# A change to a kernel

A Trainium2 kernel in raw Bass. Each change is traced through the code before it is run; then its result is given, and at the end why.

## The inputs

From the reference program:

~~~python
kernel_name = 'mk_hybrid_d2_jaxref_r8_c39de5'
~~~

The reference program's inputs, by name, type and shape:

~~~text
L0_attn_a_x: float32 [1, 2048, 128]
L0_attn_a_qkv_w: float32 [384, 128]
L0_attn_a_qkv_b: float32 [384]
L0_attn_a_out_w: float32 [128, 128]
L0_attn_a_out_b: float32 [128]
L0_attn_b_wq: float32 [128, 128]
L0_attn_b_bq: float32 [128]
L0_attn_b_wk: float32 [32, 128]
L0_attn_b_bk: float32 [32]
L0_attn_b_wv: float32 [32, 128]
L0_attn_b_bv: float32 [32]
L0_attn_b_wo: float32 [128, 128]
L0_attn_b_bo: float32 [128]
L0_ffn_Wq: float32 [128, 512]
L0_ffn_Wk: float32 [128, 512]
L0_ffn_Wv: float32 [128, 512]
L0_ffn_Wqa: float32 [128, 64]
L0_ffn_Wqb: float32 [64, 512]
L0_ffn_Wka: float32 [128, 64]
L0_ffn_Wkb: float32 [64, 512]
L0_ffn_Wg1a: float32 [128, 16]
L0_ffn_Wg1b: float32 [16, 512]
L0_ffn_bg1: float32 [512]
L0_ffn_Wg2a: float32 [128, 16]
L0_ffn_Wg2b: float32 [16, 512]
L0_ffn_bg2: float32 [512]
L0_ffn_We: float32 [128, 4]
L0_ffn_Wga: float32 [128, 64]
L0_ffn_Wgb: float32 [64, 512]
L0_ffn_norm_w: float32 [64]
L0_ffn_Wo: float32 [512, 128]
L1_attn_a_in_proj_w: float32 [128, 512]
L1_attn_a_conv_w: float32 [256, 1, 4]
L1_attn_a_conv_b: float32 [256]
L1_attn_a_x_proj_w: float32 [256, 40]
L1_attn_a_dt_proj_w: float32 [8, 256]
L1_attn_a_dt_proj_b: float32 [256]
L1_attn_a_A_log: float32 [256, 16]
L1_attn_a_Dparam: float32 [256]
L1_attn_a_out_proj_w: float32 [256, 128]
L1_attn_b_p20_decay_log: float32 [64]
L1_attn_b_p20_theta: float32 [64]
L1_attn_b_ctrl_W: float32 [128, 544]
L1_attn_b_ctrl_b: float32 [544]
L1_attn_b_p20c_W: float32 [128, 384]
L1_attn_b_qconv_w: float32 [128, 4]
L1_attn_b_kconv_w: float32 [128, 4]
L1_attn_b_vconv_w: float32 [128, 4]
L1_attn_b_mnorm_scale: float32 [8]
L1_attn_b_vnorm_scale: float32 [128]
L1_attn_b_ramp_logit: float32 [128]
L1_attn_b_out_W: float32 [256, 128]
L1_attn_b_out_b: float32 [128]
L1_ffn_gate_w: float32 [8, 128]
L1_ffn_gate_bias: float32 [8]
L1_ffn_w1: float32 [8, 128, 128]
L1_ffn_w3: float32 [8, 128, 128]
L1_ffn_w2: float32 [8, 128, 128]
L1_ffn_sw1: float32 [256, 128]
L1_ffn_sw3: float32 [256, 128]
L1_ffn_sw2: float32 [128, 256]
~~~

## The kernel

This version passes the check below. Parts that the changes do not touch are left out, as marked.

~~~python
import math
from contextlib import ExitStack
import concourse.bass as bass
from concourse import mybir
F32 = mybir.dt.float32
BF16 = mybir.dt.bfloat16
ALU = mybir.AluOpType
ACT = mybir.ActivationFunctionType
AX = mybir.AxisListType
N = 2048
D = 128
NT = N // 128
NB = N // 512
# ... lines 14 to 18 left out
    def inc(self):
        self.made += 1
        return self.sem, self.step
# ... lines 22 to 24 left out
    def wait_ge(self, signal, n):
        if n > 0 and self.past.get(signal, 0) < n:
            self.past[signal] = n
            if n > signal.given:
                self.engine.wait_ge(signal.sem, (n - signal.given) * signal.step)
class Context:
# ... lines 31 to 50 left out
    def keep_busy(self, bank, n):
        for _ in range(n):
            self.nc.tensor.matmul(bank, self.ident_bf[:, :], self.ident_bf[:, :].unsqueeze(1).broadcast_to([128, 4, 128]), start=True, stop=True)
# ... lines 54 to 69 left out
class LayerNorm:
    def __init__(self, g, mem, banks, x_in=(), pool_from=NB, first=0, ready=None, unread=None, space=None):
# ... lines 72 to 82 left out
        self.counted, self.deviations, self.turned, self.copied, self.scaled = self.signals
# ... lines 84 to 101 left out
    def apply(self, b):
        if b < self.first:
            return
        g = self.g
        on_pool = b >= self.pool_from
        queue, engine, scaled = (g.pool, g.nc.gpsimd, self.scaled_on_pool) if on_pool else (g.dve, g.nc.vector, self.scaled)
        queue.wait_ge(self.deviations, 2 * b + 2)
        for t in range(4 * b, 4 * b + 4):
            engine.tensor_scalar(self.xn[:, t, :], g.x_tok[:, t, :], self.mv[:, t, 0:1], self.rstd[:, t:t + 1], ALU.subtract, ALU.mult).then_inc(*scaled.inc())
    def deviation(self, b):
        if b < self.first:
            return
        g, r = self.g, self.rstd[:, 4 * b:4 * b + 4]
        g.act.wait_ge(self.counted, 2 * b + 2)
        g.nc.scalar.activation(r, self.mv[:, 4 * b:4 * b + 4, 1], ACT.Ln, bias=g.eps_ln[:, :]).then_inc(*self.deviations.inc())
        g.act.wait_ge(self.deviations, 2 * b + 1)
        g.nc.scalar.activation(r, r, ACT.Exp, scale=-0.5).then_inc(*self.deviations.inc())
    def turn(self, b):
        if b < self.first:
            return
        g = self.g
        for t in range(4 * b, 4 * b + 4):
            if b >= self.pool_from:
                g.pe.wait_ge(self.scaled_on_pool, t + 1 - 4 * self.pool_from)
            else:
                g.pe.wait_ge(self.scaled, t + 1)
            i = g.nc.tensor.transpose(self.banks[b][:, tile(t % 4)], self.xn[:, t, :], g.ident[:, :])
        i.then_inc(*self.turned.inc())
    def copy(self, b):
        if b < self.first:
            return
        g = self.g
        g.act.wait_ge(self.turned, b + 1)
        if self.unread:
            g.act.wait_ge(*self.unread(b))
        g.nc.scalar.copy(g.xnT[:, blk(b)], self.banks[b][:, :]).then_inc(*self.copied.inc())
def layer_norm_T(g, first=0):
    with ExitStack() as mem:
        norm = LayerNorm(g, mem, g.ps[0:NB], first=first)
        for b in range(NB):
            norm.statistics(b)
            if b > 0:
                norm.apply(b - 1)
            norm.deviation(b)
            if b > 0:
                norm.turn(b - 1)
                norm.copy(b - 1)
        norm.apply(NB - 1)
        norm.turn(NB - 1)
# ... lines 151 to 153 left out
class Ring:
    def __init__(self, banks, uses, readers, after=None):
        self.banks, self.uses, self.readers, self.after = banks, uses, readers, after
        self.at = {use: i for i, use in enumerate(uses)}
    def bank(self, u, t):
        return self.banks[self.at[u, t] % len(self.banks)]
    def read_out(self, i):
        u, t = self.uses[i]
        signal, per, first = self.readers[u]
        return signal, per * t + first
    def before(self, u, t):
# ... lines 165 to 167 left out
        return self.after.last(i + len(self.banks)) if self.after else (self.read_out(0)[0], 0)
    def last(self, k):
        return self.read_out(max(i for i in range(len(self.uses)) if i % len(self.banks) == k))
# ... lines 171 to 185 left out
def attention(g, w, weights_in, x_in=(), beside=None):
    nc, pe, dve, act, pool, sp = g.nc, g.pe, g.dve, g.act, g.pool, g.sp
    with ExitStack() as mem:
        norm = LayerNorm(g, mem, g.ps[4:8], x_in)
# ... lines 190 to 230 left out
        uses = []
        for n in steps:
            uses += [("exp", n, x) for x in range(2) if 0 <= n < UNITS_ALL]
            uses += [("turn", s, 0) for s in range(STAGES) if n == turn_at(s)]
        at = {use: i for i, use in enumerate(uses)}
        def bank(*use):
            return Eb[at[use] % 3]
        def bank_read(*use):
            i = at[use] - 3
            if i < 0:
                return (bias_made, 1) if i == -3 else (v_copied, NB)
            what, n, x = uses[i]
            return (exped, 2 * n + x + 1) if what == "exp" else (max_copied, n + 1)
# ... lines 244 to 250 left out
        def on_pe():
# ... lines 252 to 290 left out
            def scores(m, x):
                s, u = m // STAGE, m % STAGE
                p, t, b = s // NB, 4 * (s % NB) + u // NB, u % NB
                if p == 0:
                    pe.wait_ge(chosen_copied, b + 2)
                else:
                    pe.wait_ge(load_k[p % 2], 6 * ((p + 1) // 2))
                if p > 0:
                    pe.wait_ge(load_q[p % 2], 6 * ((p + 1) // 2))
                elif s > 0:
                    pe.wait_ge(chosen_copied, LATE_UNIT + s)
                pe.wait_ge(maxed, m - 1)
                nc.tensor.matmul(Mb[m % 2][:, blk(x)], Q[p % 2][half_of(x, ROWS), tile(t)], K[p % 2][half_of(x, ROWS), blk(b)], start=True, stop=True).then_inc(*scored.inc())
            def scores_T(n, x):
# ... lines 305 to 307 left out
                pe.wait_ge(*bank_read("exp", n, x))
                nc.tensor.matmul(bank("exp", n, x)[:, :], K[p % 2][half_of(x, ROWS + PARTS), tile(t)], Q[p % 2][half_of(x, ROWS + PARTS), blk(j)],
                                 start=True, stop=True).then_inc(*scored_T.inc())
            def turn_max(s):
                pe.wait_ge(max_split, 4 * (s + 1))
                pe.wait_ge(*bank_read("turn", s, 0))
                nc.tensor.matmul(bank("turn", s, 0)[0:8 * PARTS, 0:128], nparts[:, :, :, :].rearrange("p x r t -> p (x r t)"), g.ident_bf[:, :],
# ... lines 315 to 348 left out
            def project(j, c):
                if j == LAST:
                    pe.wait_ge(evacuated, STAGES)
                    g.keep_busy(PVb, (4, 6)[c])
# ... lines 353 to 357 left out
            g.keep_busy(PVb, 9)
            norm.turn(0)
            g.keep_busy(PVb, 3)
            norm.turn(1)
            project_unit(0)
            norm.turn(2)
            project_unit(1)
            norm.turn(3)
# ... lines 366 to 371 left out
            for n in steps:
# ... lines 373 to 375 left out
                if m < UNITS_ALL:
                    scores(m, 1)
                if 0 <= n < UNITS_ALL:
                    scores_T(n, 1)
                if m < UNITS_ALL:
                    scores(m, 0)
# ... lines 382 to 412 left out
        def on_dve():
# ... lines 414 to 426 left out
            norm.apply(0)
            norm.statistics(2)
            norm.apply(1)
            norm.statistics(3)
            norm.apply(2)
            split_rest(0)
            norm.apply(3)
# ... lines 434 to 481 left out
        def on_act():
# ... lines 483 to 513 left out
            norm.deviation(0)
            norm.deviation(1)
            norm.copy(0)
            norm.deviation(2)
            norm.copy(1)
            cut_high(0)
            norm.deviation(3)
# ... lines 521 to 540 left out
            def exponential(n, x):
                act.wait_ge(valued, 2 * ((n - RING) // 2 + 1))
                act.wait_ge(scored_T, 2 * n + x + 1)
                nc.scalar.activation(PT[:, n % RING, x, :], bank("exp", n, x)[:, :], ACT.Exp, scale=float(HD) ** -0.5).then_inc(*exped.inc())
            def copy_max(s):
# ... lines 546 to 548 left out
                nc.scalar.copy(nrows[:, :], bank("turn", s, 0)[0:8 * PARTS, 0:128]).then_inc(*max_copied.inc())
# ... lines 550 to 625 left out
        def on_sp():
# ... lines 627 to 637 left out
            def load_keys(loaded, p):
                for x in range(2):
                    h, r = 2 * p + x, 64 * x
                    for rows, parts in ((slice(r, r + 24), 3), (slice(r + 24, r + 40), 2), (slice(r + 40, r + 48), 1)):
                        nc.sync.dma_start(K[p % 2][rows, :], ks[0:parts, bass.ts(h, HD), :]).then_inc(*loaded.inc())
# ... lines 643 to 673 left out
        on_sp()
        on_pe()
        on_dve()
        on_act()
        g.rest(x_added)
        g.close(early, dmas, main, late, norm.signals, beside.signals if beside else ())
FH, DK = 8, 64
NEXP = 4
KD = FH * DK
ST = 1 + NEXP
# ... lines 684 to 693 stand in the diff
    with ExitStack() as mem:
        sb = lambda n, s, d=F32: mem.enter_context(nc.sbuf_tensor(f"{n}{g.uid()}", s, d))
        a1T, a2T = sb("low_rank_qk", [128, N]), sb("low_rank_gates", [128, N])
        ones_at, maskT = sb("bias_rows", [128, 1]), sb("expert_maskT", [NEXP, N])
        maskR = sb("expert_mask_rows", [128, N], BF16)
        selR = sb("expert_select", [128, NEXP, 128], BF16)
        head_ones = sb("head_ones", [128, 2, DK])
        mask, prob = sb("expert_mask", [128, NT, NEXP]), sb("expert_prob", [128, NT, NEXP])
        rw, rws, et = sb("expert_weight", [128, NT]), sb("expert_weight_scaled", [128, NT]), sb("expert_tmp", [128, NT])
        half, half_dense = sb("half_mask", [128, NT, NEXP, 8]), sb("half_dense", [128, 4, 8])
# ... lines 704 to 706 left out
        cum_s = sb("same_expert_cum", [128, NT, 128])
# ... lines 708 to 713 left out
        gk, ab = two("log_decay", [128, 2, KD]), sb("abs_logit", [128, 2, KD])
        eg, en = sb("exp_cum", [128, 2, KD]), sb("exp_neg_cum", [128, 2, KD])
# ... lines 716 to 727 left out
        Abank, Obank, Dbank = g.ps[3:5], g.ps[5:7], g.ps[7]
        logits = Dbank[:, 0:EARLY * NEXP].rearrange("p (t e) -> p t e", e=NEXP)
        turned_halves = Dbank[:, 256:512].rearrange("p (r s x) -> p r s x", r=4, x=8)[:, :, 8 - ST:8, :]
        norm = LayerNorm(g, mem, None, first=normed)
        zeroed, constants, masks_begun, rows_begun = s_zero = g.signals("states_zeroed constants masks_begun rows_begun")
        s_front = g.signals("low_made low_copied gates_low gates_copied logits_made routed logits_exped mask_turned mask_copied same_made same_masked rows_made")
        low_made, low_copied, gates_low, gates_copied, logits_made, routed, logits_exped, mask_turned, mask_copied, same_made, same_masked, rows_made = s_front
        s_gate = g.signals("gate_projected gate_exped gate_logged gate_sigmoid gate_made")
        gate_projected, gate_exped, gate_logged, gate_sigmoid, gate_made = s_gate
        s_gates = g.signals("gate_logits abs_made gate_exp gate_log gates_made cums_made exp_cums halves_made halves_exped halves_turned second_kept")
        gate_logits, abs_made, gate_exp, gate_log, gates_made, cums_made, exp_cums, halves_made, halves_exped, halves_turned, second_kept = s_gates
        s_keys = g.signals("v_made v_copied v_masked k_low k_steps k_exped k_made k_decayed q_low q_kept q_expert q_made q_dense")
        v_made, v_copied, v_masked, k_low, k_steps, k_exped, k_made, k_decayed, q_low, q_kept, q_expert, q_made, q_dense = s_keys
# ... lines 741 to 744 left out
        s_end = g.signals("squared gated sums_made sums_log rms_made normalised projected x_added")
        squared, gated, sums_made, sums_log, rms_made, normalised, projected, x_added = s_end
        readers = dict(g0=(gates_made, 2, 1), g1=(gates_made, 2, 2), v=(v_copied, 1, 1), klow=(k_steps, 7, 2), rs=(sums_log, 1, 1), gp=(gate_made, 1, 1),
                       cum0=(exp_cums, 2, 1), cum1=(exp_cums, 2, 2), rows=(halves_exped, 1, 1), out=(x_added, 1, 1), kvd=(state_added, 3, 0), k1=(k_decayed, 1, 1),
                       q2=(q_kept, 1, 1), tk1=(k1T, 1, 1), q1=(q_dense, 1, 1), tk0=(k0T, 1, 1), tq1=(q1T, 1, 1), tq0=(q0T, 1, 1),
                       turned=(norm.copied, 1, 1), low=(low_copied, 1, 1), glow=(gates_copied, 1, 1), mask=(mask_copied, 1, 1), same=(same_masked, 1, 1),
                       logit=(routed, 2, ROUTED_FIRST))
        uses = []
        for t in range(NT):
            tile_uses = [(u, t + USES_AHEAD.get(u, 1)) for u in TILE_USES if t + USES_AHEAD.get(u, 1) < NT]
# ... lines 755 to 762 stand in the diff
        ring = Ring(g.ps[0:3], uses, readers, entry)
        part = lambda u, t: entry if (u, t) in entry.at else ring
        bank, bank_read = lambda u, t: part(u, t).bank(u, t), lambda u, t: part(u, t).before(u, t)
        norm.banks = [bank("turned", b) for b in range(NB)]
        gate_bank = lambda t: entry.bank("gp", 0) if t == 0 else Dbank
        first_logits = lambda b: logits[:, 0:EARLY, :] if b == 0 else bank("logit", b)[:, 0:4 * NEXP].rearrange("p (t e) -> p t e", e=NEXP)
        unused = next(k for k in range(3) if ring.banks[k] is not bank("rs", NT - 1) and ring.banks[k] is not bank("out", NT - 1))
        def on_pool():
            nc.gpsimd.memset(ones_at[:, :], 0.0).then_inc(*constants.inc())
            pool.wait_ge(constants, 1)
# ... lines 773 to 833 left out
        def on_pe():
            def low_gates(b):
                pe.wait_ge(norm.copied, b + 1)
                pe.wait_ge(*bank_read("glow", b))
                nc.tensor.matmul(bank("glow", b)[0:113, :], w["Wa"][:, 128:241], g.xnT[:, blk(b)], start=True, stop=True).then_inc(*gates_low.inc())
            def low_rank(b):
                pe.wait_ge(*bank_read("low", b))
                nc.tensor.matmul(bank("low", b)[:, :], w["Wa"][:, 0:128], g.xnT[:, blk(b)], start=True, stop=True).then_inc(*low_made.inc())
            def route(b):
                if b > 0:
                    pe.wait_ge(*bank_read("logit", b))
# ... lines 845 to 847 left out
            def turn(b):
                pe.wait_ge(*bank_read("turned", b))
                norm.turn(b)
# ... lines 851 to 862 left out
            def gate_project(t):
                if t == 0:
                    pe.wait_ge(*entry.before("gp", 0))
                else:
                    pe.wait_ge(q_masked, t)
                pe.wait_ge(gates_copied, t // 4 + 1)
                for r in range(4):
                    i = nc.tensor.matmul(gate_bank(t)[:, tile(r)], w["Wc"][0:64, tile(r)], a2T[0:64, tile(t)], start=True, stop=True)
                i.then_inc(*gate_projected.inc())
            def gate_logit(t, k):
                u, r = f"g{k}", 64 + 32 * k
                pe.wait_ge(gates_copied, t // 4 + 1)
                pe.wait_ge(*bank_read(u, t))
                nc.tensor.matmul(bank(u, t)[:, :], a2T[r:r + 17, tile(t)], w["Wc"][r:r + 17, :], start=True, stop=True).then_inc(*gate_logits.inc())
            def values(t):
                pe.wait_ge(*bank_read("v", t))
                nc.tensor.matmul(bank("v", t)[:, :], g.xnT[:, tile(t)], w["Wp"][:, 1024:1536], start=True, stop=True).then_inc(*v_made.inc())
            def low_keys(t):
# ... lines 881 to 895 stand in the diff
                    for k, lhs in ((0, half_dense[:, :, :]), (1, half[:, t, :, :])):
                        i = nc.tensor.matmul(bank("rows", t)[64 * r + 32 * k:64 * r + 32 * k + 32, 0:KD // 2], lhs.rearrange("p s x -> p (s x)"),
                                             every_other(gk[t % 2][:, k, :], r), start=True, stop=True)
                i.then_inc(*halves_made.inc())
            def turn_halves(t):
                pe.wait_ge(halves_exped, t + 1)
                pe.wait_ge(second_kept, t)
                pe.wait_ge(q_masked, t)
                pe.wait_ge(gate_made, t + 1 if t else 0)
                for c in range(2):
                    i = nc.tensor.transpose(Dbank[:, 256 + 128 * c:384 + 128 * c], eh_rows[:, tile(c)], g.ident[:, :])
                i.then_inc(*halves_turned.inc())
            def keys(t):
                pe.wait_ge(*bank_read("k1", t))
                nc.tensor.matmul(bank("k1", t)[:, :], g.xnT[:, tile(t)], w["Wp"][:, 512:1024], start=True, stop=True).then_inc(*k_made.inc())
            def low_queries(t):
                pe.wait_ge(*bank_read("q2", t))
                nc.tensor.matmul(bank("q2", t)[:, :], a1T[0:64, tile(t)], w["Wb"][0:64, :], start=True, stop=True).then_inc(*q_low.inc())
            def queries(t):
                pe.wait_ge(*bank_read("q1", t))
                nc.tensor.matmul(bank("q1", t)[:, :], g.xnT[:, tile(t)], w["Wp"][:, 0:512], start=True, stop=True).then_inc(*q_made.inc())
            def turn_heads(u, t, src, k):
                pe.wait_ge(*bank_read(u, t))
# ... lines 919 to 921 left out
            def turn_k1(t):
                pe.wait_ge(k_steps, 7 * t + 7)
                turn_heads("tk1", t, kg[t % 2], 1).then_inc(*k1_turned.inc())
# ... lines 925 to 927 left out
            def turn_q1(t):
                pe.wait_ge(q_expert, t + 1)
                turn_heads("tq1", t, qg, 1).then_inc(*q1_turned.inc())
            def turn_q0(t):
                pe.wait_ge(q_dense, t + 1)
                turn_heads("tq0", t, qg, 0).then_inc(*q0_turned.inc())
            def scores(t, k):
                q = t % 2
                pe.wait_ge((k0T, k1T)[k], t + 1)
                pe.wait_ge((q0T, q1T)[k], t + 1)
                for y in range(4):
                    for x in range(2):
                        if t == 0 and y == 0 and k == 0:
                            pe.wait_ge(*entry.last(3 + x))
                        if k == 0:
                            pe.wait_ge(state_added, 3 * (t - 1) + x + 1)
                        else:
                            pe.wait_ge(scores_masked, 4 * t + x + 1)
                        i = nc.tensor.matmul(Abank[x][:, tile(y)], kT[q][half_of(x), k, y, :], qT[q][half_of(x), k, y, :], start=True, stop=True)
                        if y == 3:
                            i.then_inc(*scored.inc())
            def spread_experts(t):
# ... lines 950 to 952 left out
                for e in range(NEXP):
                    i = nc.tensor.matmul(Dbank[:, tile(e)], selR[:, e, :], maskR[:, tile(t)], start=True, stop=True)
# ... lines 955 to 987 left out
            def update_dense(t):
                pe.wait_ge(*bank_read("kvd", t + 1))
# ... lines 990 to 992 left out
            def sum_squares(t):
                pe.wait_ge(squared, t + 1)
                pe.wait_ge(*bank_read("rs", t))
                nc.tensor.matmul(bank("rs", t)[:, :], head_ones[:, :, :].rearrange("p x e -> p (x e)"), flat(o_q), start=True, stop=True).then_inc(*sums_made.inc())
            def project(t):
                pe.wait_ge(normalised, t + 1)
                pe.wait_ge(*bank_read("out", t))
# ... lines 1000 to 1003 left out
            g.keep_busy(Dbank, 9)
            turn(0)
            g.keep_busy(Dbank, 2)
            low_gates(0)
            route(0)
            low_rank(0)
            gate_logit(0, 0)
            gate_logit(0, 1)
            low_keys(0)
            low_queries(0)
            turn_mask(entry, 0)
# ... lines 1015 to 1029 stand in the diff
            for t in range(NT):
# ... lines 1031 to 1041 stand in the diff
                    gate_project(t + 1)
                if t + 2 < NT:
                    gate_logit(t + 2, 0)
                    gate_logit(t + 2, 1)
                inter(t)
                if not after:
                    pe.wait_ge(*ring.last(unused))
                    g.keep_busy(ring.banks[unused], 15)
                intra(t)
                if after:
                    update(t, 0)
                    update(t, 1)
                    update_dense(t)
                    keys(t + 1)
                    queries(t + 1)
                if not after:
                    g.keep_busy(ring.banks[unused], 5)
                sum_squares(t)
                if not after:
                    g.keep_busy(ring.banks[unused], 8)
                if after:
                    turn_k0(t + 1)
                    turn_q0(t + 1)
# ... lines 1065 to 1073 stand in the diff
                if t in LATE_MASKS:
                    same_expert(ring, LATE_MASKS[t])
                if t == LATE_BLOCKS:
                    for b in range(1, NB):
                        low_gates(b)
                        low_rank(b)
                        route(b)
        def on_dve():
            def highest_logit(b):
                r, done = slice(4 * b, 4 * b + 4), 0 if b == 0 else ROUTED_FIRST + 2 * b - 2
# ... lines 1084 to 1112 left out
            def mask_same(r, b):
# ... lines 1114 to 1116 left out
                nc.vector.tensor_tensor(cum_s[:, 4 * b:4 * b + 4, :], same, four(g.cum[:, :]), ALU.mult)
                nc.vector.tensor_tensor(tri_s[:, 4 * b:4 * b + 4, :], same, four(g.tri[:, :]), ALU.mult).then_inc(*same_masked.inc())
            def weigh_gate(t):
                dve.wait_ge(gate_sigmoid, t + 1)
                dve.wait_ge(gated, t - 1)
                nc.vector.scalar_tensor_tensor(flat(gate[t % 2]), gate_bank(t)[:, :], w["norm"], sg[:, :], ALU.mult, ALU.mult).then_inc(*gate_made.inc())
            def finish_gates(t):
                for k in range(2):
                    dve.wait_ge(gate_log, t + 1)
                    dve.wait_ge(halves_made, t - 1)
                    nc.vector.scalar_tensor_tensor(gk[t % 2][:, k, :], bank(f"g{k}", t)[:, :], 0.0, ab[:, k, :], ALU.min, ALU.subtract).then_inc(*gates_made.inc())
# ... lines 1128 to 1135 left out
            def normalise_keys(t):
# ... lines 1137 to 1147 left out
                dve.wait_ge(exp_cums, 2 * t + 2)
                nc.vector.tensor_tensor(k[:, 1, :], k[:, 1, :], en[:, 1, :], ALU.mult).then_inc(*k_steps.inc())
            def decay_keys(t):
                dve.wait_ge(k_made, t + 1)
                dve.wait_ge(exp_cums, 2 * t + 1)
                dve.wait_ge(kv_dense, t - 1)
                nc.vector.tensor_tensor(kg[t % 2][:, 0, :], bank("k1", t)[:, :], en[:, 0, :], ALU.mult).then_inc(*k_decayed.inc())
            def expert_queries(t):
                dve.wait_ge(q_kept, t + 1)
                dve.wait_ge(exp_cums, 2 * t + 2)
                nc.vector.tensor_tensor(qg[:, 1, :], qg[:, 1, :], eg[:, 1, :], ALU.mult).then_inc(*q_expert.inc())
            def dense_queries(t):
                dve.wait_ge(q_made, t + 1)
                dve.wait_ge(q0_turned, t)
                nc.vector.scalar_tensor_tensor(qg[:, 0, :], bank("q1", t)[:, :], DK ** -0.5, eg[:, 0, :], ALU.mult, ALU.mult).then_inc(*q_dense.inc())
# ... lines 1163 to 1176 left out
            def mask_queries(t):
# ... lines 1178 to 1180 left out
                nc.vector.tensor_tensor(qm[:, :, :, :], qT[t % 2][:, 1, :, :].unsqueeze(1).broadcast_to([128, NEXP, 4, 128]),
                                        Dbank[:, :].rearrange("p (e t) -> p e t", e=NEXP).unsqueeze(2).broadcast_to([128, NEXP, 4, 128]), ALU.mult).then_inc(*q_masked.inc())
# ... lines 1183 to 1198 left out
            norm.statistics(0)
            norm.apply(0)
            norm.statistics(1)
            highest_logit(0)
            choose_experts(0, first)
            norm.statistics(2)
            subtract_max(0)
            finish_gates(0)
            mask_same(entry, 0)
            normalise_keys(0)
# ... lines 1209 to 1215 stand in the diff
            for t in range(NT):
# ... lines 1217 to 1228 stand in the diff
                    expert_queries(t + 1)
                if t + 2 < NT:
                    finish_gates(t + 2)
                if after:
                    add_state(t, 0)
                    add_state(t, 1)
                    add_state_dense(t)
# ... lines 1236 to 1242 stand in the diff
                if t == LATE_BLOCKS:
                    for b in range(1, NB):
                        highest_logit(b)
                    choose_experts(1, others)
                if t in LATE_MASKS:
                    mask_same(ring, LATE_MASKS[t])
        def on_act():
            def copy_low_gates(b):
                act.wait_ge(gates_low, b + 1)
                act.wait_ge(constants, 3)
# ... lines 1253 to 1256 left out
            def exp_logits(k, r):
                act.wait_ge(routed, 2 if k == 0 else ROUTED_FIRST + 6)
                nc.scalar.activation(prob[:, r, :], prob[:, r, :], ACT.Exp).then_inc(*logits_exped.inc())
# ... lines 1260 to 1262 left out
            def sigmoid(t):
                act.wait_ge(gate_projected, t + 1)
                act.wait_ge(gate_made, t)
                nc.scalar.activation(sg[:, :], gate_bank(t)[:, :], ACT.Exp, scale=-1.0).then_inc(*gate_exped.inc())
# ... lines 1267 to 1269 left out
                nc.scalar.activation(sg[:, :], sg[:, :], ACT.Exp, scale=-1.0).then_inc(*gate_sigmoid.inc())
            def gate_magnitude(t):
                for k in range(2):
                    act.wait_ge(gate_logits, 2 * t + k + 1)
                    act.wait_ge(gates_made, 2 * t)
                    nc.scalar.activation(ab[:, k, :], bank(f"g{k}", t)[:, :], ACT.Abs).then_inc(*abs_made.inc())
            def softplus(t):
                act.wait_ge(abs_made, 2 * t + 2)
                nc.scalar.activation(ab[:, :, :], ab[:, :, :], ACT.Exp, scale=-1.0).then_inc(*gate_exp.inc())
                act.wait_ge(gate_exp, t + 1)
                nc.scalar.activation(ab[:, :, :], ab[:, :, :], ACT.Ln, bias=1.0).then_inc(*gate_log.inc())
            def copy_values(t):
                act.wait_ge(v_made, t + 1)
                act.wait_ge(kv_dense, t - 1)
                nc.scalar.copy(v_t[t % 2][:, :, :].rearrange("p h e -> p (h e)"), bank("v", t)[:, :]).then_inc(*v_copied.inc())
            def keep_queries(t):
                act.wait_ge(q_low, t + 1)
                act.wait_ge(q1_turned, t)
                act.wait_ge(routed, 7 if t < EARLY else ROUTED)
                nc.scalar.activation(qg[:, 1, :], bank("q2", t)[:, :], ACT.Copy, scale=rws[:, t:t + 1]).then_inc(*q_kept.inc())
# ... lines 1290 to 1301 stand in the diff
                nc.scalar.activation(eh_rows[:, :], bank("rows", t)[:, 0:KD // 2], ACT.Exp, scale=1 / 16.0).then_inc(*halves_exped.inc())
            def copy_k1T(t):
                act.wait_ge(k1_turned, t + 1)
                nc.scalar.copy(kT[t % 2][:, 1, :, :].rearrange("p r t -> p (r t)"), bank("tk1", t)[:, :]).then_inc(*k1T.inc())
            def copy_q1T(t):
                act.wait_ge(q1_turned, t + 1)
                nc.scalar.copy(qT[t % 2][:, 1, :, :].rearrange("p r t -> p (r t)"), bank("tq1", t)[:, :]).then_inc(*q1T.inc())
            def copy_k0T(t):
                act.wait_ge(k0_turned, t + 1)
                nc.scalar.copy(kT[t % 2][:, 0, :, :].rearrange("p r t -> p (r t)"), bank("tk0", t)[:, :]).then_inc(*k0T.inc())
# ... lines 1312 to 1323 left out
            def rms(t):
                act.wait_ge(sums_made, t + 1)
                nc.scalar.activation(flat(o_q), bank("rs", t)[:, :], ACT.Ln, bias=g.eps_ln[:, :], scale=1.0 / DK).then_inc(*sums_log.inc())
                act.wait_ge(sums_log, t + 1)
                nc.scalar.activation(flat(o_q), flat(o_q), ACT.Exp, scale=-0.5).then_inc(*rms_made.inc())
            first, others = slice(0, EARLY), slice(EARLY, NT)
            norm.deviation(0)
            norm.copy(0)
            copy_low_gates(0)
            exp_logits(0, first)
            copy_low_rank(0)
            gate_magnitude(0)
            copy_mask(entry, 0)
            softplus(0)
# ... lines 1338 to 1361 stand in the diff
                    softplus(t + 2)
                if after:
                    sigmoid(t + 1)
                copy_out(t)
                square(t)
                rms(t)
                if after:
                    copy_k0T(t + 1)
# ... lines 1370 to 1378 stand in the diff
                        copy_low_rank(b)
                    exp_logits(1, others)
                if t in LATE_MASKS:
                    copy_mask(ring, LATE_MASKS[t])
        on_pool()
        on_pe()
        on_dve()
        on_act()
        g.rest(x_added)
        g.close(s_zero, norm.signals, s_front, s_gate, s_gates, s_keys, s_turn, s_out, s_end)
# ... lines 1389 to 1391 left out
def mamba(g, w, weights_in):
    nc, pe, dve, act, pool = g.nc, g.pe, g.dve, g.act, g.pool
    with ExitStack() as mem:
# ... lines 1395 to 1406 left out
        norm = LayerNorm(g, mem, g.ps[3:7])
# ... lines 1408 to 1421 left out
        uses = []
        for b in range(NB):
            uses += [(u, b + 1) for u in FRONT_USES if b + 1 < NB]
            uses += [("out", b - 1)] if b > 0 else []
            uses += [(u, b + 1) for u in ("p2", "p3") if b + 1 < NB]
            uses += [("v0", b + 2)] if b + 2 < NB else []
        ring = Ring(g.ps[7:8], uses + [("out", NB - 1)], readers, after=entry)
        part = lambda u, b: entry if (u, b) in entry.at else ring
        bank, before = lambda u, b: part(u, b).bank(u, b), lambda u, b: part(u, b).before(u, b)
# ... lines 1431 to 1487 left out
        def on_pe():
# ... lines 1489 to 1505 left out
            def rows(b):
# ... lines 1507 to 1551 left out
            g.keep_busy(Eb[0], 7)
# ... lines 1553 to 1555 left out
            norm.turn(0)
            convolve(0, 0, (3, 2, 1, 0))
            convolve(0, 1, (3, 2, 1, 0))
            norm.turn(1)
            norm.turn(2)
            norm.turn(3)
            rows(0)
# ... lines 1563 to 1571 left out
            for m in range(M):
# ... lines 1573 to 1576 left out
                if b + 1 < NB:
                    if n in (0, 1):
                        convolve(b + 1, 1, (3, 2) if n == 0 else (1, 0))
                    if n == 3:
                        rows(b + 1)
# ... lines 1582 to 1593 left out
        def on_dve():
# ... lines 1595 to 1662 left out
            norm.apply(0)
# ... lines 1664 to 1668 left out
            for b in range(1, NB):
                norm.apply(b)
# ... lines 1671 to 1688 left out
        def on_act():
# ... lines 1690 to 1722 left out
            def exponential(b):
                act.wait_ge(dt_read, 4 * b + 4)
                nc.scalar.activation(ee[:, :, :], ee[:, :, :], ACT.Exp, scale=-1.0).then_inc(*e_made.inc())
# ... lines 1726 to 1733 left out
            def decay(m):
# ... lines 1735 to 1737 left out
                for c in range(2):
                    act.wait_ge(scanned, 2 * m + c - 2)
                    nc.scalar.activation(decay_bank(m, c)[:, :], dt[:, c, unit_blk(m)], ACT.Exp, scale=negA[:, c, m % NS:m % NS + 1]).then_inc(*decay_made.inc())
# ... lines 1741 to 1747 left out
            for c in range(2):
                for q in range(CONV):
                    nc.scalar.activation(diagonal[:, c, q, :], g.ident[:, :], ACT.Copy, scale=w["conv_w"][:, c, q:q + 1]).then_inc(*diagonal_made.inc())
            nc.scalar.activation(negA[:, :, :], w["A_log"], ACT.Exp).then_inc(*A_exped.inc())
            norm.deviation(0)
            norm.deviation(1)
            norm.copy(0)
            norm.deviation(2)
            norm.deviation(3)
# ... lines 1757 to 1818 left out
def moe(g, w, weights_in, beside=None, store=None, normed=0, ahead=0):
    nc, pe, dve, act, pool = g.nc, g.pe, g.dve, g.act, g.pool
    with ExitStack() as mem:
# ... lines 1822 to 1831 left out
        norm = LayerNorm(g, mem, (g.ps[7], g.ps[6], g.ps[5], g.ps[7]), first=normed)
# ... lines 1833 to 1862 left out
        def on_pe():
# ... lines 1864 to 1895 left out
            if not normed:
                g.keep_busy(Bb[1], 14)
            norm.turn(0)
            norm.turn(1)
# ... lines 1900 to 1902 left out
            norm.turn(2)
# ... lines 1904 to 1907 left out
            norm.turn(3)
# ... lines 1909 to 1927 left out
            for r in range(len(shared), len(runs)):
# ... lines 1929 to 1931 left out
                if in_last(r, 4):
                    pe.wait_ge(following.copied, runs[r][1] - 4)
                    following.turn(runs[r][1] - 4)
            down_project(len(runs) - 1)
        def on_dve():
# ... lines 1937 to 1997 left out
            norm.apply(0)
            norm.apply(1)
            norm.statistics(2)
            norm.statistics(3)
            norm.apply(2)
            norm.apply(3)
# ... lines 2004 to 2024 left out
            for r in range(len(shared), len(runs)):
# ... lines 2026 to 2031 left out
                if in_last(r, 3):
                    following.apply(u - 3)
            add_x(len(runs) - 1)
        def on_act():
# ... lines 2036 to 2042 left out
            norm.deviation(0)
            norm.deviation(1)
            norm.copy(0)
            norm.deviation(2)
            norm.copy(1)
            norm.deviation(3)
# ... lines 2049 to 2054 left out
            nc.scalar.activation(sc[:, :, :], sc[:, :, :], ACT.Exp).then_inc(*logits_exped.inc())
            nc.scalar.preload_act_table(ACT.Silu)
            for r in range(1, len(runs)):
# ... lines 2058 to 2061 left out
                if ahead and r == routed_unit(NB - 1, 1):
                    nc.scalar.preload_act_table_set("natural_log_exp_and_others")
                    for b in range(ahead):
                        following.deviation(b)
# ... lines 2066 to 2089 left out
class RotationAngles:
# ... lines 2091 to 2096 left out
    def on_act(self):
# ... lines 2098 to 2105 left out
        nc.scalar.activation(cc(8), self.decay_log, ACT.Exp).then_inc(*self.decays.inc())
        act.wait_ge(self.decays, 1)
        nc.scalar.activation(cc(9), cc(8), ACT.Exp, scale=-1.0).then_inc(*self.decays.inc())
# ... lines 2109 to 2203 left out
def delta(g, w, tables, decay_start, made, weights_in):
    nc = g.nc
    with ExitStack() as mem:
# ... lines 2207 to 2209 left out
        q, k, bv = sb("queries", [128, N]), sb("keys", [128, N]), sb("beta_values", [128, N])
# ... lines 2211 to 2216 left out
        KN, KB, QB = [spread_out(flat[:, 0:N + N // HD], HD + 1)], [spread_out(flat[:, 2 * N:3 * N], HD)], [spread_out(pad[:, 0:N], HD)]
# ... lines 2218 to 2223 left out
        S = [sb(f"state{i}", [128, 2, SEG, HD + 1]) for i in range(2)]
# ... lines 2225 to 2256 left out
def delta_front(g, w, tables, r, weights_in, constants, swap, ones, npT, bd, selk, k, bv, dec, by_step, ramp, pad, KN, KB, QB):
    nc, pe, dve, act, pool = g.nc, g.pe, g.dve, g.act, g.pool
    with ExitStack() as mem:
# ... lines 2260 to 2269 left out
        dsts, squares, norm = (q, k, bv), (x2, x1), (pads[0], pads[1])
# ... lines 2271 to 2284 left out
        s_dve = g.signals("sine_made key_steps query_steps turned rested scanned unturned npd_made p20_added normed copied_on_dve cosine_turned keys_scaled values_scaled")
        sine_made, key_steps, query_steps, turned, rested, scanned, unturned, npd_made, p20_added, normed, copied_on_dve, cosine_turned, keys_scaled, values_scaled = s_dve
        CONSTANTS = 8 + HD
        rows = [(ap, home, i) for ap, home in ((keys_by_step, KB), (scaled_by_step, KN), (queries_by_step, QB)) for i in range(HD)]
# ... lines 2289 to 2292 left out
        row_home = lambda m: rows[m][1][:, :, :, rows[m][2]]
# ... lines 2294 to 2307 left out
        def on_pe():
            def turn(src, before, b):
                pe.wait_ge(sine_made, before + b + 1)
                nc.tensor.matmul(g.ps[b], swap[:, :], src[:, blk(b)], start=True, stop=True).then_inc(*swapped.inc())
# ... lines 2312 to 2339 left out
            def spread_row(m):
                source, _, i = rows[m]
# ... lines 2342 to 2355 left out
            for b in range(NORMED_AHEAD):
                turn(g.xnT, -NB, b)
            control(0, 0)
            ln.turn(NB - 1)
# ... lines 2360 to 2362 left out
            turn(g.xnT, -NB, NB - 1)
# ... lines 2364 to 2370 left out
            for b in range(NB):
                turn(inv, 0, b)
# ... lines 2373 to 2389 left out
        def on_dve():
# ... lines 2391 to 2403 left out
            ln.apply(NB - 1)
# ... lines 2405 to 2408 left out
            nc.vector.tensor_tensor(npT[:, :], npT[:, :], x2[:, :], ALU.add).then_inc(*turned.inc())
            dve.wait_ge(turned, 1)
# ... lines 2411 to 2464 left out
        def on_act():
# ... lines 2466 to 2470 left out
            def inverse_norm(n):
# ... lines 2472 to 2475 left out
                nc.scalar.activation(norm[i][:, blk(b)], norm[i][:, blk(b)], ACT.Exp, scale=-0.5).then_inc(*norms_exp.inc())
            ln.deviation(NB - 1)
# ... lines 2478 to 2497 left out
            for b in range(NB):
                act.wait_ge(sums_made, b + 1)
                nc.scalar.activation(CT[:, blk(b)], g.ps[b], ACT.Ln, bias=g.eps_rms[:, :], scale=1.0 / D).then_inc(*var_log.inc())
                act.wait_ge(var_log, b + 1)
                nc.scalar.activation(CT[:, blk(b)], CT[:, blk(b)], ACT.Exp, scale=-0.5).then_inc(*var_exp.inc())
# ... lines 2503 to 2515 left out
            for m in range(3 * HD):
                if not by_dve[m]:
                    if rows[m][0] is scaled_by_step:
# ... lines 2519 to 2529 left out
def delta_steps(g, w, selk, by_step, bv, dec, KN, KB, QB, S, ou, npT, ones, gt, base):
    nc, pe, dve, act, pool = g.nc, g.pe, g.dve, g.act, g.pool
    with ExitStack() as mem:
# ... lines 2533 to 2540 left out
        signals = g.signals("cleared start_made spread copied products predicted updates_made state_added decayed queried summed outs_copied base_made base_read gates_made gates_read")
        cleared, start_made, spread, copied, products, predicted, updates_made, state_added, decayed, queried, summed, outs_copied, base_made, base_read, gates_made, gates_read = signals
# ... lines 2543 to 2549 left out
        uses = []
        for s in range(STEPS):
            ahead = EACH * (s // GRP + 1) + SPREADS * (s % GRP)
            if s // GRP + 1 < GROUPS:
                uses += [("row", m) for m in range(ahead, min(ahead + SPREADS, EACH * (s // GRP + 2)))]
            if base_at(s) is not None:
                uses.append(("base", base_at(s)))
        at = {use: i for i, use in enumerate(uses)}
        bank = lambda *use: g.ps[at[use] % 4]
        def bank_read(*use):
            i = at[use] - 4
            if i < 0:
                return copied, 0
            kind, n = uses[i]
            return (copied, copies_of(n)) if kind == "row" else (base_read, n + 1)
# ... lines 2565 to 2580 left out
        def on_pe():
            def spread_row(m):
                grp, n = m // EACH, m % EACH
                cols = sources[n // HD][:, grp * GRP * SEG:(grp + 1) * GRP * SEG]
                pe.wait_ge(*bank_read("row", m))
# ... lines 2586 to 2595 left out
            def project_base(t):
                pe.wait_ge(*bank_read("base", t))
                nc.tensor.matmul(bank("base", t)[:, 0:128], npT[:, tile(t)], w["out"][:, 1, :], start=True, stop=False)
                nc.tensor.matmul(bank("base", t)[:, 0:128], ones[:, :], w["out_b"], start=False, stop=True).then_inc(*base_made.inc())
            def project_gate(t):
# ... lines 2601 to 2604 left out
                nc.tensor.matmul(o, ones[:, :], w["gate_b"], start=False, stop=True).then_inc(*gates_made.inc())
# ... lines 2606 to 2647 left out
        def on_act():
# ... lines 2649 to 2667 left out
            def make_gate(b):
                act.wait_ge(gates_made, 4 * b + 4)
# ... lines 2670 to 2691 left out
def delta_end(g, w, bd, q, gt, base, ramp, KB, QB, fin, S0, ou, spare, from_steps):
    nc, pe, dve, act, pool = g.nc, g.pe, g.dve, g.act, g.pool
    of_steps, outs_copied, base_read, gates_read = from_steps
    with ExitStack() as mem:
# ... lines 2696 to 2701 left out
        scale = float(HD) ** -0.5
# ... lines 2703 to 2706 left out
        def on_pool():
# ... lines 2708 to 2716 left out
            for b in range(NB - 1):
# ... lines 2718 to 2720 left out
                following.apply(b)
        def on_pe():
# ... lines 2723 to 2746 left out
            def finish(b, k):
# ... lines 2748 to 2751 left out
                if k == 6 and b > 0:
                    pe.wait_ge(summed, b)
                    following.turn(b - 1)
# ... lines 2755 to 2760 left out
            for b, k in late:
                if k in (3, 5):
                    g.keep_busy(g.ps[1], (11, 9)[k == 5])
                finish(b, k)
        def on_dve():
            nc.vector.tensor_scalar(ramp[:, :], w["mnorm"], scale, None, ALU.mult).then_inc(*scale_made.inc())
# ... lines 2767 to 2805 left out
        def on_act():
            for b in range(NB):
                act.wait_ge(summed, b + 1)
                nc.scalar.activation(t1[:, blk(b)], o_[:, blk(b)], ACT.Square, scale=scale).then_inc(*squared.inc())
                if b > 0:
                    following.deviation(b - 1)
                act.wait_ge(norms_made, b + 1)
                nc.scalar.activation(t2[:, blk(b)], g.ps[2], ACT.Ln, bias=g.eps_rms[:, :], scale=1.0 / HD).then_inc(*norms_log.inc())
                act.wait_ge(norms_log, b + 1)
                nc.scalar.activation(t2[:, blk(b)], t2[:, blk(b)], ACT.Exp, scale=-0.5).then_inc(*norms_exp.inc())
# ... lines 2816 to 2841 left out
def build(nc):
# ... lines 2843 to 2852 left out
    g.ident, g.tri, g.cum = keep("ident", [128, 128]), keep("tri", [128, 128]), keep("cum", [128, 128])
# ... lines 2854 to 2856 left out
    g.ones_row, rows = keep("ones_row", [1, 128]), keep("row_biases_sb", [128, 2 * D])
# ... lines 2858 to 2867 left out
    nc.gpsimd.memset(rows[:, :], 0.0).then_inc(*row_zeroed.inc())
    def load_mixer(name, k):
        a = src[name]
        nc.sync.dma_start(mixer_w[:, 0:a.shape[1]], a).then_inc(*mixer_in.inc())
        if k is not None:
            sp.wait_ge(row_zeroed, 1)
            nc.sync.dma_start(rows[0:1, :], row_src[k:k + 1, :]).then_inc(*mixer_in.inc())
# ... lines 2875 to 2898 left out
    nc.vector.tensor_scalar(g.cum[:, :], g.tri[:, :], g.half_col[:, 0:1], None, ALU.subtract).then_inc(*cum_made.inc())
    nc.vector.tensor_copy(g.ident_bf[:, :], g.ident[:, :]).then_inc(*cum_made.inc())
    nc.scalar.preload_act_table_set("natural_log_exp_and_others")
    row_1, row_2 = rows[0:1, 0:D], rows[0:1, D:2 * D]
# ... lines 2903 to 2914 left out
    with ExitStack() as mem:
# ... lines 2916 to 2923 left out
        delta(g, dict(views(mixer_w, DELTA_COLS), gate_b=rows[:, 0:D], out_b=rows[:, D:2 * D]), tables, rotation[:, 7:8], made, mixer_in)
    def store(b):
        rows = out[0].rearrange("(t p) d -> p t d", p=128)
        nc.sync.dma_start(rows[:, 4 * b:4 * b + 4, :], g.x_tok[:, 4 * b:4 * b + 4, :]).then_inc(*stored.inc())
# ... lines 2928 to 2930 left out
def kernel(**a):
# ... lines 2932 to 2937 left out
    rows = [b[256:384], a["L0_attn_a_out_b"]]
# ... lines 2939 to 2944 left out
    rows += [again(f("bv")), f("bo")]
# ... lines 2946 to 2970 left out
    rows += [b[416:544], f("out_b")]
    inputs = dict(x=a["L0_attn_a_x"][0], attn_a=attn_a, attn_b=attn_b, gla=gla, mamba=mamba_w, moe=moe_w, delta=delta_w,
                  row_biases=np.concatenate(rows).reshape(-1, 256))
# ... lines 2974 to 2978 left out
~~~

## The check

Each version is built for the chip and then run in the instruction-level simulator with its race detector on. The run must end, and the outputs must be finite and agree with the reference within bounds. A version can fail by a data race, a semaphore race, a deadlock, NaN or inf, wrong values, a read of memory that it has not written, or a refusal by the build. The simulator fills memory that was never written with NaN and refuses most reads of bytes that still belong to an earlier tile.

## Change 1, to the kernel above

~~~diff
--- before.py
+++ after.py
@@ -684,10 +684,10 @@
 EARLY, ROUTED_FIRST, ROUTED = 4, 13, 30
 TILE_USES = "cum0 cum1 v rows q2 klow g0 g1 kvd k1 q1 rs tk0 tq0 tk1 tq1 out".split()
 USES_AHEAD = dict(rs=0, out=0, g0=2, g1=2)
-LATE_TURNS, LATE_BLOCKS = 0, 1
+LATE_TURNS, LATE_BLOCKS = {0: (1,), 1: (2, 3)}, 1
 LATE_MASKS = {2: 1, 3: 2, 4: 3}
 ENTRY_USES = (("turned", 0), ("glow", 0), ("low", 0), ("g0", 0), ("g1", 0), ("klow", 0), ("q2", 0), ("mask", 0), ("v", 0), ("same", 0),
-              ("cum0", 0), ("cum1", 0), ("k1", 0), ("q1", 0), ("g0", 1), ("g1", 1), ("gp", 0), ("rows", 0), ("tk1", 0), ("tq1", 0),
+              ("cum0", 0), ("cum1", 0), ("k1", 0), ("q1", 0), ("rows", 0), ("g0", 1), ("g1", 1), ("tk1", 0), ("tq1", 0), ("gp", 0),
               ("tk0", 0), ("tq0", 0))
 def gla_ffn(g, w, weights_in, normed=0):
     nc, pe, dve, act, pool = g.nc, g.pe, g.dve, g.act, g.pool
@@ -755,8 +755,8 @@
             if t in LATE_MASKS:
                 tile_uses = tile_uses[:-1] + [("mask", LATE_MASKS[t]), tile_uses[-1], ("same", LATE_MASKS[t])]
             uses += tile_uses
-            if t == LATE_TURNS:
-                uses = uses[:-1] + [("turned", b) for b in range(1, NB)] + uses[-1:]
+            if t in LATE_TURNS:
+                uses = uses[:-1] + [("turned", b) for b in LATE_TURNS[t]] + uses[-1:]
             if t == LATE_BLOCKS:
                 uses += [(u, b) for b in range(1, NB) for u in ("glow", "low", "logit")]
         entry = Ring(g.ps[0:7], ENTRY_USES, readers)
@@ -881,15 +881,15 @@
                 pe.wait_ge(*bank_read("klow", t))
                 pe.wait_ge(low_copied, t // 4 + 1)
                 nc.tensor.matmul(bank("klow", t)[:, :], a1T[64:128, tile(t)], w["Wb"][64:128, :], start=True, stop=True).then_inc(*k_low.inc())
-            def cumulate(t):
-                for k, lhs in ((0, g.cum[:, :]), (1, cum_s[:, t, :])):
-                    u = f"cum{k}"
-                    pe.wait_ge(gates_made, 2 * t + k + 1)
-                    if k == 1:
-                        pe.wait_ge(same_masked, t // 4 + 1)
-                    pe.wait_ge(*bank_read(u, t))
-                    nc.tensor.matmul(bank(u, t)[:, :], lhs, gk[t % 2][:, k, :], start=True, stop=True).then_inc(*cums_made.inc())
+            def cumulate(t, k):
+                u = f"cum{k}"
+                pe.wait_ge(gates_made, 2 * t + k + 1)
+                if k == 1:
+                    pe.wait_ge(same_masked, t // 4 + 1)
+                pe.wait_ge(*bank_read(u, t))
+                nc.tensor.matmul(bank(u, t)[:, :], (g.cum[:, :], cum_s[:, t, :])[k], gk[t % 2][:, k, :], start=True, stop=True).then_inc(*cums_made.inc())
             def halves(t):
+                pe.wait_ge(gates_made, 2 * t + 2)
                 pe.wait_ge(*bank_read("rows", t))
                 pe.wait_ge(masks_begun, 3)
                 for r in range(2):
@@ -1015,15 +1015,15 @@
             values(0)
             same_expert(entry, 0)
             keys(0)
+            g.keep_busy(Dbank, 2)
+            cumulate(0, 0)
+            halves(0)
+            cumulate(0, 1)
+            queries(0)
             gate_logit(1, 0)
             gate_logit(1, 1)
-            queries(0)
-            cumulate(0)
-            halves(0)
-            g.keep_busy(Dbank, 6)
-            gate_project(0)
+            turn_k1(0)
             turn_halves(0)
-            turn_k1(0)
             turn_q1(0)
             turn_k0(0)
             turn_q0(0)
@@ -1031,11 +1031,16 @@
                 after = t + 1 < NT
                 scores(t, 0)
                 spread_experts(t)
+                if t == 0:
+                    gate_project(0)
+                    scores(0, 1)
                 if after:
-                    cumulate(t + 1)
+                    cumulate(t + 1, 0)
+                    cumulate(t + 1, 1)
                     values(t + 1)
                     halves(t + 1)
-                scores(t, 1)
+                if t > 0:
+                    scores(t, 1)
                 if after:
                     low_keys(t + 1)
                     low_queries(t + 1)
@@ -1065,9 +1070,8 @@
                     turn_halves(t + 1)
                     turn_k1(t + 1)
                     turn_q1(t + 1)
-                if t == LATE_TURNS:
-                    for b in range(1, NB):
-                        turn(b)
+                for b in LATE_TURNS[t] if t in LATE_TURNS else ():
+                    turn(b)
                 if t in LATE_MASKS:
                     turn_mask(ring, LATE_MASKS[t])
                 project(t)
@@ -1209,7 +1213,6 @@
             expert_queries(0)
             decay_keys(0)
             dense_queries(0)
-            finish_gates(1)
             dve.wait_ge(zeroed, 2)
             state_decay(0)
             norm.statistics(3)
@@ -1217,12 +1220,11 @@
                 after = t + 1 < NT
                 mask_scores(t, 0)
                 if t == 0:
-                    weigh_gate(0)
+                    finish_gates(1)
                 mask_queries(t)
                 mask_scores(t, 1)
-                if t == LATE_TURNS:
-                    for b in range(1, NB):
-                        norm.apply(b)
+                if t == 0:
+                    weigh_gate(0)
                 if after:
                     subtract_max(t + 1)
                     normalise_keys(t + 1)
@@ -1236,7 +1238,11 @@
                     decay_keys(t + 1)
                     dense_queries(t + 1)
                     weigh_gate(t + 1)
+                if t in (0, 1):
+                    norm.apply(2 * t + 1)
                 normalise(t)
+                if t == 0:
+                    norm.apply(2)
                 if after:
                     state_decay(t + 1)
                 add_x(t)
@@ -1290,12 +1296,11 @@
             def exp_keys(t):
                 act.wait_ge(k_steps, 7 * t + 2)
                 nc.scalar.activation(kg[t % 2][:, 1, :], kg[t % 2][:, 1, :], ACT.Exp).then_inc(*k_exped.inc())
-            def exp_cumulated(t):
-                for k in range(2):
-                    act.wait_ge(cums_made, 2 * t + k + 1)
-                    act.wait_ge(q_dense, t)
-                    nc.scalar.activation(eg[:, k, :], bank(f"cum{k}", t)[:, :], ACT.Exp, scale=1 / 16.0)
-                    nc.scalar.activation(en[:, k, :], bank(f"cum{k}", t)[:, :], ACT.Exp, scale=-1 / 16.0).then_inc(*exp_cums.inc())
+            def exp_cumulated(t, k):
+                act.wait_ge(cums_made, 2 * t + k + 1)
+                act.wait_ge(q_dense, t)
+                nc.scalar.activation(eg[:, k, :], bank(f"cum{k}", t)[:, :], ACT.Exp, scale=1 / 16.0)
+                nc.scalar.activation(en[:, k, :], bank(f"cum{k}", t)[:, :], ACT.Exp, scale=-1 / 16.0).then_inc(*exp_cums.inc())
             def exp_half(t):
                 act.wait_ge(halves_made, t + 1)
                 act.wait_ge(halves_turned, t)
@@ -1338,24 +1343,28 @@
             copy_values(0)
             keep_queries(0)
             exp_keys(0)
+            exp_cumulated(0, 0)
+            exp_half(0)
+            exp_cumulated(0, 1)
             gate_magnitude(1)
-            exp_cumulated(0)
-            softplus(1)
-            exp_half(0)
             copy_k1T(0)
             copy_q1T(0)
             copy_k0T(0)
             copy_q0T(0)
+            softplus(1)
             sigmoid(0)
-            for b in range(1, NB):
-                norm.deviation(b)
             for t in range(NT):
                 after = t + 1 < NT
                 if after:
-                    exp_cumulated(t + 1)
+                    exp_cumulated(t + 1, 0)
+                    exp_cumulated(t + 1, 1)
                     copy_values(t + 1)
                     exp_half(t + 1)
                     keep_queries(t + 1)
+                if t == 0:
+                    for b in range(1, NB):
+                        norm.deviation(b)
+                if after:
                     exp_keys(t + 1)
                 if t + 2 < NT:
                     gate_magnitude(t + 2)
@@ -1370,9 +1379,8 @@
                     copy_q0T(t + 1)
                     copy_k1T(t + 1)
                     copy_q1T(t + 1)
-                if t == LATE_TURNS:
-                    for b in range(1, NB):
-                        norm.copy(b)
+                for b in LATE_TURNS[t] if t in LATE_TURNS else ():
+                    norm.copy(b)
                 if t == LATE_BLOCKS:
                     for b in range(1, NB):
                         copy_low_gates(b)
~~~

### Trace

1. Hunks in order.
   - Constants: `LATE_TURNS` becomes a dict. `ENTRY_USES` moves `rows` ahead of `g0,1` and `gp` behind `tq1`.
   - Ring uses: `turned` 1 goes in at tile 0, and 2 and 3 at tile 1.
   - PE helpers: `cumulate` takes `k`, and `halves` gains `gates_made, 2 * t + 2`.
   - PE prologue: order is `keep_busy(Dbank, 2)`, cum0, halves, cum1, queries, `gate_logit(1, *)`, `turn_k1`. `gate_project(0)` moves into trip 0.
   - PE loop: `scores(0, 1)` comes before the cumulates, and turns are split over trips 0 and 1.
   - DVE: `finish_gates(1)`, `weigh_gate(0)` and `norm.apply(1..3)` move.
   - ACT: `exp_cumulated` is split, and `softplus(1)`, the deviations and the copies move.

2. Entry ring, seven banks, new indices: turned 0, glow 1, low 2, g0 3, g1 4, klow 5, q2 6, mask 7, v 8, same 9, cum0 10, cum1 11, k1 12, q1 13, rows 14, g0,1 15, g1,1 16, tk1 17, tq1 18, gp 19, tk0 20, tq0 21. Banks are rows 0, g0,1 1, g1,1 2, tk1 3, tq1 4, gp 5, tk0 6, tq0 0.
   Predecessors are rows←mask (`mask_copied` 1), g0,1←v (`v_copied` 1), g1,1←same (`same_masked` 1), tk1←cum0 (`exp_cums` 1), tq1←cum1 (`exp_cums` 2), gp←k1 (`k_decayed` 1), tk0←q1 (`q_dense` 1) and tq0←rows (`halves_exped` 1). Each signal comes from the last reader of that bank. PE issue order differs from list order only for gp, whose bank 5 nobody else in the list takes afterwards.

3. Does `keep_busy(Dbank, 2)` overwrite router logits still being read? Logits sit in Dbank columns 0:16. The readers table gives a logit bank as free after two `routed` increments per block, which `highest_logit` makes. `same_expert(entry, 0)` precedes the filler on PE and consumes the mask that `copy_mask(entry, 0)` makes, which is derived from those logits. Its own wait lines are left out, but its operand cannot exist before `highest_logit(0)` is done. By data flow the filler is late enough.

4. `halves(0)` now precedes `cumulate(0, 1)`. It reads both halves of `gk[0]`, and the added wait is `gates_made` ≥ 2, which is `finish_gates(0)` complete. It also reads `half[:, 0]`, whose writer is left out. If `choose_experts(0, first)` writes it on DVE, that call is ahead of `finish_gates(0)` in a strict FIFO queue.

5. The reverse hazard: `finish_gates(2)` rewrites `gk[0]` after `halves_made` ≥ 1, and `halves_made` 1 no longer implies that `cumulate(0, 1)` has read `gk[0][:, 1]`. However, DVE passed `dve.wait_ge(exp_cums, 2 * t + 2)` in `normalise_keys(0)`, and ACT makes `exp_cums` 2 only after `cums_made` 2. That line orders the read first. For t ≥ 1 cumulates still precede halves.

6. Prologue cycle test.
   - ACT: exp_cumulated(0,0) needs `cums_made` 1, exp_half `halves_made` 1, and exp_cumulated(0,1) `cums_made` 2, the same order in which PE makes them.
   - `queries(0)` needs `q_kept` 1, earlier on ACT. `gate_magnitude(1)` needs `gate_logits` 4 and `gates_made` 2, both made without later ACT work.
   - `turn_k1` needs `k_steps` 7, from DVE after `exp_cums` 2.
   - The four ACT copies follow PE turns k1, q1, k0, q0. `turn_halves(0)` needs only `halves_exped` 1 and zero thresholds.

   No cycle appears.

7. Trip 0. PE issues scores(0,0), spread, gate_project(0), scores(0,1), cumulate(1,*). `scores(0, 0)` waits `entry.last(3)` = `k1T` 1 and `entry.last(4)` = `q1T` 1, correct for the new occupants. DVE runs mask_scores(0,0), `finish_gates(1)` (`gate_log` 2, from softplus(1) after copy_q0T(0)), mask_queries(0), mask_scores(0,1), weigh_gate(0). ACT holds at `sigmoid(0)` for `gate_projected` 1, which PE supplies without needing DVE beyond `k_decayed` 1. `spread_experts` has its waits left out. Printed `turn_halves` takes `gate_made, t + 1 if t else 0`, so gate 0 is not a Dbank matter. `scores(0, 1)` needs `scores_masked` 1 and 2, from mask_scores(0,0). Then cumulate(1,0) needs `gates_made` 3 and finds it. The chain advances.

8. Main ring entry. cum0,1 on bank 0 waits `q0T` 1. cum1,1 on bank 1 waits `gates_made` 3 (g0,1 read). v,1 on bank 2 waits `gates_made` 4 (g1,1 read). ACT's Abs reads of those banks precede through `gate_log`. All three resolve on time.

9. Late turns. Ring indices at tile 0: tq0,1 13, tk1,1 14, tq1,1 15, turned1 16, out0 17. turned1 waits `q0T` 2, out0 `k1T` 2, and cum1,2 (19) `norm.copied` 2. At tile 1, turned2 is 34, turned3 35, out1 36 and glow1 37, with waits `q0T` 3, `k1T` 3, `q1T` 3 and `copied` 3. ACT's copies 2 and 3 come before `copy_low_gates(1)`, and PE's turns before `low_gates(1)`. The total of uses is unchanged, so `unused` picks as before.
   `norm.apply(1)` waits `deviations` 4, made on ACT after keep_queries(1), which needs nothing later on DVE. Statistics(3) precedes the loop, so `counted` 8 is reachable. `add_x(0)` and `add_x(1)` touch tiles 0 and 1, while the applies read tiles 4 to 15. PE's turn(1) follows apply(1), and turns 2 and 3 at trip 1 follow apply(2) and apply(3), none of which waits on that trip's `project`.

10. Is gp's new bank safe against `Obank = g.ps[5:7]`? Bank 5's last occupant was tq1, and is now gp, read by `weigh_gate(0)` on DVE. PE's printed waits between gate_project(0) and `inter(0)` are `gates_made`, `exp_cums`, `halves_exped`, `q_kept`, `v_copied` and `q_masked` 1. None covers `gate_made` 1. The wait at the first write of Obank lies in the left-out lines 955 to 987. The printed twin for Abank takes `entry.last(3 + x)`, which follows the table by itself. An equivalent `entry.last(5)` would now yield `(gate_made, 1)`, reachable because weigh_gate(0) needs only sigmoid(0) and earlier DVE work. The printed lines neither prove nor refute it.

11. `eg`/`en` reuse still waits `q_dense` ≥ t, and `sg` reuse waits `gate_made` ≥ t. The gate for t = 0 is still made before `gate_made` 2, so counts stay in order. Operands keep their shapes, and `(g.cum[:, :], cum_s[:, t, :])[k]` selects what the old loop did.

12. Weighing: no printed line yields a fault. The riskiest new access is the gp read in bank 5 against the first Obank write, closed only if the unseen wait is table-driven. The `gk[0]` overwrite is closed by `dve.wait_ge(exp_cums, 2 * t + 2)`. The forecast is a pass, with a bank-5 race as the main alternative.

Verdict before the run: it passes the check (chance of passing: 77 in 100).

### Result

The version passed the check. It also gave the right result on a Trainium2 chip.

## Why change 1 passed

A near version failed with a data race:

~~~text
RaceCondition: Single-core race (core 0)
READ(log_decay0_141) without proper synchronization with prior op WRITE(log_decay0_141) which is DVE instruction #687, but this READ is only synchronized with DVE instructions through #686.
Prior Instruction I-13802 : DVE TensorScalarPtr out=[dt.float32@log_decay0_141_set+512:[[1024, 128], [1, 512]]] in=[dt.float32@banks_set+2048:[[4096, 128], [1, 512]], 0, dt.float32@abs_logit_143_set+512:[[1024, 128], [1, 512]]] op0=AluOpType.min reverse0=False op1=AluOpType.subtract reverse1=False apply_transpose=False is_tensor_scalar_addr=False is_scalar_tensor_tensor=True is_tensor_tensor_scan=False negate_second_output=False  update:S[gates_made_186]++1
[cut]
~~~

From that version to this one:

~~~diff
--- before.py
+++ after.py
@@ -890,4 +890,5 @@
                 nc.tensor.matmul(bank(u, t)[:, :], (g.cum[:, :], cum_s[:, t, :])[k], gk[t % 2][:, k, :], start=True, stop=True).then_inc(*cums_made.inc())
             def halves(t):
+                pe.wait_ge(gates_made, 2 * t + 2)
                 pe.wait_ge(*bank_read("rows", t))
                 pe.wait_ge(masks_begun, 3)
~~~

The easiest place to break was the split of `cumulate`. In the earlier kernel, `halves(0)` had no `gates_made` wait of its own. It ran after `cumulate(0)`, whose second pass waited `2 * t + k + 1` = 2, so both halves of `gk[0]` were finished. Now the order is `cumulate(0, 0)`, `halves(0)`, `cumulate(0, 1)`. Only `gates_made` 1 is covered before `halves(0)`, yet `every_other(gk[t % 2][:, k, :], r)` reads k = 0 and k = 1. The added `pe.wait_ge(gates_made, 2 * t + 2)` asks for 2 at t = 0 and closes the gap.

The near version lacks exactly that line. Its message names the write of `log_decay0_141_set+512`, the k = 1 half of `gk[0]`, by DVE instruction #687. The `AluOpType.min` then `subtract` form and the `gates_made_186` update match `finish_gates`. The source offset 2048 floats is bank 4, where the entry table puts `("g1", 0)`. The read was ordered only through #686. The reader is cut from the message; it is likely the first k = 1 matmul of `halves(0)`.

The rule comes from the message: a cross-engine read needs a wait covering the producing write. The opposite hazard, `finish_gates(2)` overwriting `gk[0]`, is held off by `dve.wait_ge(exp_cums, 2 * t + 2)` in `normalise_keys(0)`.

The trace in hindsight. The forecast was right. Step 4 decided it, by tying the new wait to both halves of `gk[0]`.

- Step 2, "differs from list order only for gp", is false: `k1` is issued before `cum0` and `cum1`, and `rows` before `cum1` and `q1`. These sit in different banks (5, 3, 4, 0, 6), so nothing breaks.
- Step 7, "without needing DVE beyond `k_decayed` 1", is false: `turn_q0(0)` waits `q_dense` 1, which DVE makes later.
- Step 10's list of printed waits omits `scores_masked` 2, among others; still none covers `gate_made` 1.

Step 3 used left-out lines, though `keys(0)` waits `k_steps` 2, behind `highest_logit(0)` on DVE. Steps 4 and 10 also rested on left-out lines. The pass settles, for the simulator, the doubt about bank 5 and `Obank`; the closing line remains unprinted.

To carry over. When a combined helper is split and another reader is moved between its parts, check which waits that reader inherited from the part now behind it, and compare the count with every slice it reads.
